# Last GNN stage reworked: bias as a 65th matmul row, and the final layer norm and output stores pipelined by chunk pairs

A Trainium2 kernel in raw Bass, reviewed for correctness before it was run.

## The reference

~~~python
import numpy as np
import jax
import jax.numpy as jnp
def _softmax(x, axis=-1):
    return jax.nn.softmax(x, axis=axis)
def _gelu(x):
    return jax.nn.gelu(x, approximate=True)
def _silu(x):
    return jax.nn.silu(x)
def _sigmoid(x):
    return jax.nn.sigmoid(x)
def _layernorm(x, axis=-1, eps=1e-05):
    m = jnp.mean(x, axis=axis, keepdims=True)
    v = jnp.var(x, axis=axis, keepdims=True)
    return (x - m) / jnp.sqrt(v + eps)
def _scatter_add(tgt, idx, src, axis=0):
    return tgt.at[idx].add(src)
def _segment_sum(src, seg, n):
    return jax.ops.segment_sum(src, seg, n)
kernel_name = 'mk_gnn_resnorm_d2_gnn_r8_4a3621'
def setup_inputs(seed: int=0):
    np.random.seed(seed)
    _w = jnp.asarray
    def _rec_inputs():
        import jax
        import jax.numpy as jnp
        _gk = jax.random.key(seed)
        x = -0.000202 + 1 * jax.random.normal(jax.random.fold_in(_gk, 1), (12500, 64), jnp.float32)
        _s = jax.random.randint(jax.random.fold_in(_gk, 2), (200000,), 0, 12500, jnp.int32)
        _d = jax.random.randint(jax.random.fold_in(_gk, 3), (200000,), 0, 12500, jnp.int32)
        _loop = jnp.arange(12500, dtype=jnp.int32)
        src = jnp.concatenate([_s, _d, _loop])
        dst = jnp.concatenate([_d, _s, _loop])
        _o = jnp.argsort(dst, stable=True)
        src = src[_o]
        dst = dst[_o]
        return (x, src, dst)
    x, src, dst = _rec_inputs()
    def _L0_gnn_setup():
        import jax, jax.numpy as jnp
        import numpy as np
        N_NODES = 12500
        N_EDGES = 150000
        HID = 64
        N_LAYERS = 3
        GAMMA = -0.45
        ZETA = 1.05
        key = jax.random.key(seed)
        ks = jax.random.split(key, 8)
        s = 0.05
        return {'features': jax.random.normal(ks[0], (N_NODES, HID), jnp.float32), 'nb_W': jax.random.normal(ks[1], (N_LAYERS, HID, HID), jnp.float32) * s, 'nb_b': jnp.zeros((N_LAYERS, HID), jnp.float32), 'self_W': jax.random.normal(ks[2], (N_LAYERS, HID, HID), jnp.float32) * s, 'self_b': jnp.zeros((N_LAYERS, HID), jnp.float32), 'att1_W': jax.random.normal(ks[3], (N_LAYERS, 2 * HID, HID), jnp.float32) * s, 'att1_b': jnp.zeros((N_LAYERS, HID), jnp.float32), 'att2_W': jax.random.normal(ks[4], (N_LAYERS, HID, 1), jnp.float32) * s, 'att2_b': jnp.zeros((N_LAYERS, 1), jnp.float32), 'row': jax.random.randint(ks[5], (N_EDGES,), 0, N_NODES, jnp.int32), 'col': jax.random.randint(ks[6], (N_EDGES,), 0, N_NODES, jnp.int32)}
    _L0_gnn_all = _L0_gnn_setup()
    _L0_gnn_in = {k: v for k, v in _L0_gnn_all.items() if k in ('nb_W', 'nb_b', 'self_W', 'self_b', 'att1_W', 'att1_b', 'att2_W', 'att2_b')}
    del _L0_gnn_all
    def _L1_gnn_setup():
        import jax, jax.numpy as jnp
        import numpy as np
        N_NODES = 12500
        N_EDGES = 156250
        D_FEAT = 64
        UNITS = 64
        key = jax.random.key(seed)
        k1, k2, k3 = jax.random.split(key, 3)
        features = jax.random.normal(k1, (N_NODES, D_FEAT), dtype=jnp.float32)
        edge_index = jax.random.randint(k2, (2, N_EDGES), 0, N_NODES, dtype=jnp.int64)
        weight = jax.random.normal(k3, (D_FEAT, UNITS), dtype=jnp.float32) * (1.0 / np.sqrt(D_FEAT))
        bias = jnp.zeros((UNITS,), dtype=jnp.float32)
        return {'features': features, 'edge_index': edge_index, 'weight': weight, 'bias': bias}
    _L1_gnn_all = _L1_gnn_setup()
    _L1_gnn_in = {k: v for k, v in _L1_gnn_all.items() if k in ('weight', 'bias')}
    del _L1_gnn_all
    return {'x': x, 'src': src, 'dst': dst, 'L0_gnn_nb_W': _L0_gnn_in['nb_W'], 'L0_gnn_nb_b': _L0_gnn_in['nb_b'], 'L0_gnn_self_W': _L0_gnn_in['self_W'], 'L0_gnn_self_b': _L0_gnn_in['self_b'], 'L0_gnn_att1_W': _L0_gnn_in['att1_W'], 'L0_gnn_att1_b': _L0_gnn_in['att1_b'], 'L0_gnn_att2_W': _L0_gnn_in['att2_W'], 'L0_gnn_att2_b': _L0_gnn_in['att2_b'], 'L1_gnn_weight': _L1_gnn_in['weight'], 'L1_gnn_bias': _L1_gnn_in['bias']}
def reference(x, src, dst, L0_gnn_nb_W, L0_gnn_nb_b, L0_gnn_self_W, L0_gnn_self_b, L0_gnn_att1_W, L0_gnn_att1_b, L0_gnn_att2_W, L0_gnn_att2_b, L1_gnn_weight, L1_gnn_bias):
    import jax
    import jax.numpy as jnp
    def _L0_gnn_ref(features, nb_W, nb_b, self_W, self_b, att1_W, att1_b, att2_W, att2_b, row, col):
        import jax, jax.numpy as jnp
        import numpy as np
        N_NODES = 12500
        N_EDGES = 150000
        HID = 64
        N_LAYERS = 3
        GAMMA = -0.45
        ZETA = 1.05
        n = features.shape[0]
        x = features
        out = features
        for l in range(N_LAYERS):
            f1 = jax.nn.relu(x[row] @ nb_W[l] + nb_b[l])
            f2 = jax.nn.relu(x[col] @ self_W[l] + self_b[l])
            h = jax.nn.relu(jnp.concatenate([f1, f2], axis=1) @ att1_W[l] + att1_b[l])
            log_alpha = (h @ att2_W[l] + att2_b[l])[:, 0]
            mask = jnp.clip(jax.nn.sigmoid(log_alpha) * (ZETA - GAMMA) + GAMMA, 0.0, 1.0)
            rowsum = jax.ops.segment_sum(mask, row, num_segments=n) + 1e-06
            d_inv_sqrt = jnp.clip(rowsum ** (-0.5), 0.0, 10.0)
            vals = mask * d_inv_sqrt[row] * d_inv_sqrt[col]
            x = jax.ops.segment_sum(vals[:, None] * x[col], row, num_segments=n)
            out = out + x
        return out
    def _L1_gnn_ref(features, edge_index, weight, bias):
        import jax, jax.numpy as jnp
        import numpy as np
        N_NODES = 12500
        N_EDGES = 156250
        D_FEAT = 64
        UNITS = 64
        num_nodes = features.shape[0]
        row = edge_index[0]
        col = edge_index[1]
        ones = jnp.ones(row.shape[0], dtype=features.dtype)
        degrees = jax.ops.segment_sum(ones, row, num_segments=num_nodes)
        deg_inv_sqrt = jnp.power(degrees, -0.5)
        deg_inv_sqrt = jnp.where(jnp.isfinite(deg_inv_sqrt), deg_inv_sqrt, 0.0)
        w = deg_inv_sqrt[row] * deg_inv_sqrt[col]
        msgs = features[col] * w[:, None]
        propagated = jax.ops.segment_sum(msgs, row, num_segments=num_nodes)
        h = propagated @ weight + bias
        return jax.nn.relu(h)
    edge_index = jnp.stack([src, dst])
    x = _layernorm(x + _L0_gnn_ref(x, L0_gnn_nb_W, L0_gnn_nb_b, L0_gnn_self_W, L0_gnn_self_b, L0_gnn_att1_W, L0_gnn_att1_b, L0_gnn_att2_W, L0_gnn_att2_b, src, dst), axis=-1)
    x = _layernorm(x + _L1_gnn_ref(x, edge_index, L1_gnn_weight, L1_gnn_bias), axis=-1)
    return x
_drawn_inputs = setup_inputs
def setup_inputs(seed=0):
    import zlib
    import numpy as np
    out = dict(_drawn_inputs(seed))
    spreads = {'L0_gnn_nb_b': (0.0, 0.8),
     'L0_gnn_self_b': (0.0, 0.8),
     'L0_gnn_att1_b': (0.0, 0.8),
     'L0_gnn_att2_b': (0.0, 0.8),
     'L1_gnn_bias': (0.0, 0.1)}
    factors = {'L0_gnn_nb_W': 8.0, 'L0_gnn_self_W': 8.0, 'L0_gnn_att1_W': 8.0, 'L0_gnn_att2_W': 8.0}
    for name, (base, spread) in spreads.items():
        noise = np.random.default_rng([zlib.crc32(name.encode()), seed]).standard_normal(out[name].shape)
        drawn = base * np.exp(spread * noise) if base else spread * noise
        out[name] = jnp.asarray(drawn.astype(out[name].dtype))
    for name, factor in factors.items():
        out[name] = (out[name] * factor).astype(out[name].dtype)
    return out
~~~

## The kernel before

This version passed the check below.

Parts that the change does not touch are left out, as marked.

~~~python
from contextlib import ExitStack
import concourse.bass as bass
from concourse import mybir
F32 = mybir.dt.float32
BF16 = mybir.dt.bfloat16
F8 = mybir.dt.float8e4
I32 = mybir.dt.int32
U8 = mybir.dt.uint8
ALU = mybir.AluOpType
ACT = mybir.ActivationFunctionType
AX_X = mybir.AxisListType.X
P = 128
C = 64
S = 64
CB = 7
NPL = 3
XP = 4
NG = 7
FB = 12
F = 1 << FB
PB = 7
KEY_BIT = 1 << 28
PAD_KEY = 0x7F000000
GAMMA, ZETA = -0.45, 1.05
EPS = 1e-5
# ... lines 26 to 36 left out
def gnn_kernel(nc, x, src, dst, nb_W, nb_b, self_W, self_b, att1_W, att1_b, att2_W, att2_b,
               l1_W, l1_b, out):
    N = x.shape[0]
    E = src.shape[0]
    L = nb_W.shape[0]
    NB = -(-N // P)
    NP = NB * P
    NF = P * F
    MT = NB // 2
    XT = 1
    XS = XP * S // P
    TT = MT + XT
    MS, TS = MT * P, TT * P
    OHW = TS + MS + TS
    NCH = NB // CB
    PQ_STORES = 2 * NCH
    FULL = N // P
    REST = N - FULL * P
    CUTS = [g * (TT // NG) + min(g, TT % NG) for g in range(NG + 1)]
    GROUPS = [list(range(a, b)) for a, b in zip(CUTS, CUTS[1:])]
    PIECES = ((0, 3), (3, 5), (5, 7))
    FIRST_OF = {a: i for i, (a, b) in enumerate(PIECES)}
    LAST_OF = {b - 1: i for i, (a, b) in enumerate(PIECES)}
    LAST = [b for a, b in PIECES]
    PARTS = [(2 * CUTS[g] * C, min(2 * CUTS[g + 1], NB) * C) for g in range(NG)]
    SHARES = {NG - 1: 2}
    TURNS = []
    while sum(n for _, n in TURNS) < TT:
        k = sum(n for _, n in TURNS)
        TURNS.append((k, min(3 if len(TURNS) % 2 else 4, TT - k)))
    NT = len(TURNS)
    TURNED = [next(j for j, (k, n) in enumerate(TURNS) if k + n >= CUTS[b]) + 1 for a, b in PIECES]
    OR_FROM = {next(j for j, (k, n) in enumerate(TURNS) if k + n > CUTS[a]): i for i, (a, b) in enumerate(PIECES)}
    KINDS = (("oct", 0), ("oct", 1), ("ort", 0), ("ort", 1), ("oct", 2), ("ort", 2))
    LAST_MADE = KINDS[-1]
    OR_AFTER = {("ort", 0): 0, ("ort", 1): 1, ("oct", 2): 2}
    TURNS_LATE = 12
    ROUNDS = -(-(E // S + NB) // XP)
    SLOW = ROUNDS * NB
    NC1 = NB + 1
    CHUNKS = [range(c, min(c + 33, NC1)) for c in range(0, NC1, 33)]
    ROUND2 = [range(c, min(c + 28, NC1)) for c in range(0, NC1, 28)]
    LO_PARTS = [(cs[0] * S, min(cs[-1] + 1, NB) * S) for cs in CHUNKS] + [(MS, TS)]
    LO_STORES = 2 * len(CHUNKS) + 1
    LANES = max(n for n in range(1, P + 1) if E % n == 0)
    LANE_PARTS = ((0, LANES // 16 * 16), (LANES // 16 * 16, LANES))
    T = E // LANES
    UNIT = 256
    UNITS = -(-T // UNIT)
    W = UNITS * UNIT
    assert NB % (2 * CB) == 0 and NB < P and NP > N and E <= NF - P and CUTS[NG - 1] < MT and C == S == P // 2
    assert NP < 1 << 14 and UNITS == 13 and F == 16 * UNIT
    with ExitStack() as ctx:
        def sb(name, shape, dt=F32):
            return ctx.enter_context(nc.sbuf_tensor(name, shape, dt))
        def sem(name):
            return ctx.enter_context(nc.semaphore(name))
# ... lines 94 to 122 left out
        A = [tab_f[:, a * F:(a + 1) * F] for a in range(2)]
        TR = [o.bitcast(F32)[:, 0:F] for o in oh]
# ... lines 125 to 153 left out
        XR = XT * P
# ... lines 155 to 157 left out
        PER = len(CHUNKS[0]) * C
# ... lines 159 to 175 left out
        assert yv_at + 3 * 512 <= TS
        plb = sb("plb", [P, NPL * C], BF16)
        xg = sb("xg", [P, XT * C])
        ixb = sb("ixb", [P, XT], I32)
        lg = sb("lg", [P, TT])
        sg = sb("sg", [P, TT])
        st_m = sb("st_m", [P, TT])
        mk = sb("mk", [P, TT, NPL + 1])
        mk_upper = mk[:].rearrange("p k l -> p (k l)").bitcast(BF16).rearrange("p (k l h) -> p k l h", l=NPL + 1, h=2)[:, :, :, 1]
        w1 = mk[0:C].rearrange("p k l -> p (k l)")[:, 0:C]
        b1 = mk[:].rearrange("p k l -> p (k l)")[:, C:2 * C]
        s_fld = sb("s_fld", [P, 6 * XS])
        p_all = planes[:].bitcast(BF16)[:, 0:NB * NPL * C]
        xs = extra[:, 0:2 * CB * C].rearrange("p (s n) -> p s n", s=2)
        xT = extra[0:C, 896:896 + CB * P]
        feat = extra[:, 1792:1792 + CB * P]
        pf = extra[:, 2688:2688 + 2 * CB * C].rearrange("p (s n) -> p s n", s=2)
        e_all = extra[:, 0:NB * C]
        rests = {"first": extra, "edges": mask_all, "segments": planes}
        def rest_of(where, i):
            a, b = PARTS[i]
            return rests[where][:, i % 3 * 1024:i % 3 * 1024 + b - a]
        def plane(pl, i):
            a, b = PARTS[i]
            return tab[:, pl * NB * C + a:pl * NB * C + b]
        wcat = sb("wcat", [C, P])
        bd = sb("bd", [P, P])
        bcat = sb("bcat", [P, 1])
# ... lines 204 to 223 left out
        banks = [ctx.enter_context(nc.psum_tensor(f"bank{i}", [P, 512], F32)) for i in range(8)]
        z_banks, sum_bank = banks[0:7], banks[7]
        sorted_d = nc.dram_tensor("sorted_keys", [NF // C, C], F32, kind="Internal").ap()
        sorted_flat = sorted_d.rearrange("r c -> (r c)").rearrange("(n o) -> n o", o=1)
        lo_d = nc.dram_tensor("slot_rows_cols", [NB, (TS + MS) // 4], I32, kind="Internal").ap()
        oh_d = nc.dram_tensor("one_hots", [NB, P, OHW // 4], F32, kind="Internal").ap()
        p_d = nc.dram_tensor("p_planes", [NB, P, NPL * C], BF16, kind="Internal").ap()
        q_d = nc.dram_tensor("q_table", [NP, C], F32, kind="Internal").ap()
        xd_d = nc.dram_tensor("xd_table", [NP, C], F32, kind="Internal").ap()
        srow_d = nc.dram_tensor("slow_rows", [SLOW, XP * S], F32, kind="Internal").ap()
        scol_d = nc.dram_tensor("slow_cols", [SLOW, XP * S], I32, kind="Internal").ap()
        sprow_d = nc.dram_tensor("slow_global_rows", [SLOW, XP * S], I32, kind="Internal").ap()
        smask_d = nc.dram_tensor("slow_masks", [SLOW, P * XS], F32, kind="Internal").ap()
# ... lines 237 to 315 left out
        s_xin = sem("slow_rows_in")
        w1_in = sem("last_weights_in")
        xcolT_ps = sem("xcolT_in_psum")
        colx_ready = sem("colx_ready")
        slow_dma = sem("slow_gathers")
        s_v = sem("slow_vector")
        s_p = sem("slow_tensor")
        s_a = sem("slow_scalar")
        s_out = sem("slow_out")
        out_ready = sem("out_ready")
        out_done = sem("out_done")
        block = ctx.enter_context(nc.Block())
        SORT_T = list(range(FB + 1, FB + PB + 1))
        F_TILES = [[8 * q + i if i < 8 else 16 + 8 * q + i - 8 for i in range(16)] for q in range(2)]
        HALVES = ((0, 4), (4, CB - 4))
        view = "p (b c) -> p b c"
        x3, w3, t3, e3 = (a.rearrange(view, c=C) for a in (x_cur[:], work[:, 0:NB * C], total[:], e_all))
        def table(d):
            return d.rearrange("(b p) c -> p b c", p=P)
        def tiles(a):
# ... lines 336 to 352 left out
        SLOT_FREE = [7, 5, 6, 8, 9, 10, 11]
        SLOW_V, SLOW_MASK = 11, 7
# ... lines 355 to 367 left out
        def over_rows(eng, t0, n0, body):
            body(value(eng, t0), value(eng, n0), 0, False)
            with eng.Fori(0, NB - 1) as i:
                body(eng.snap(t0 + 1 + i), eng.snap(n0 + 1 + i), eng.snap(i + 1), True)
        def over_slow(eng, n_slow, first, body):
            with eng.Fori(0, n_slow) as i:
                at = eng.snap(i)
                body(eng.snap(first * n_slow + at), at, eng.snap(at % NB, min_val=0, max_val=NB - 1))
        @block.sync
        def _(sp):
            sp.sem_inc(xd_out, 16)
            for to, given in ((row_i, src), (col_i, dst)):
                for a, b in LANE_PARTS:
                    sp.dma_start(to[a:b, :], given.rearrange("(p t) -> p t", t=T)[a:b, :]).then_inc(edges_in, 16)
            sp.wait_ge(bd_zero, 2)
            sp.dma_start(x3[:, 0:FULL, :], table(x[0:FULL * P, :])).then_inc(x_in, 16)
            sp.dma_start(x3[0:REST, FULL, :], x[FULL * P:N, :]).then_inc(x_in, 16)
            loads = [
                (wcat_all[:, :, 0:C], nb_W.rearrange("l i o -> i l o")),
# ... lines 387 to 393 left out
            for to, given in loads:
                sp.dma_start(to, given).then_inc(weights_in, 16)
            for l in range(L):
                sp.dma_start(bcat_all[0:C, l:l + 1], nb_b[l].rearrange("(c o) -> c o", o=1)).then_inc(weights_in, 16)
# ... lines 398 to 519 left out
            def slow_loads(layer, first, edges):
                def tile(q, at, b):
                    wait_alone(sp, s_v, q * SLOW_V + 1)
                    row = bass.ds(at, 1)
                    def fields(d):
# ... lines 525 to 527 left out
                    if edges:
                        sp.dma_start(s_ix[:, 1, :], fields(sprow_d)).then_inc(s_in, 16)
                        wait_alone(sp, s_v, q * SLOW_V + 1 + SLOW_MASK)
                        sp.dma_start(smask_d[row, :].rearrange("o (p j) -> (o p) j", j=XS), s_mask).then_inc(s_out, 16)
                        wait_alone(sp, s_out, layer * n_slow * 16 + at * 16 + 16)
                    else:
                        sp.dma_start(s_mask, smask_d[row, :].rearrange("o (p j) -> (o p) j", j=XS)).then_inc(s_in, 16)
                over_slow(sp, n_slow, first, tile)
            def layer(l, first):
# ... lines 537 to 543 left out
                wait_alone(sp, rows_ready, l * (2 * NG) + 2 * NG)
                sp.dma_start(table(xd_d), w3).then_inc(xd_out, 16)
                if first:
                    for kind in KINDS:
                        sp.wait_ge(made_out[kind], NB * 16)
                    for i in range(3):
                        sp.wait_ge(or_out[i], NB * 16 + 16)
                segment_loads(l * (2 * NB) + NB, l)
                slow_loads(l, l * 2 + 1, False)
            layer(0, True)
            with sp.Fori(0, L - 1) as i:
                layer(sp.snap(i + 1), False)
            sp.wait_ge(rows_ready, (2 * L + 1) * NG)
            sp.dma_start(table(xd_d), w3).then_inc(xd_out, 16)
            segment_loads(L * 2 * NB, L)
            sp.wait_ge(or_done, L * (2 * NB) + NB + 1)
            sp.dma_start(w1, l1_W).then_inc(w1_in, 16)
            sp.dma_start(b1, l1_b.partition_broadcast(P)).then_inc(w1_in, 16)
            slow_loads(L, 2 * L, False)
            sp.wait_ge(out_ready, 1)
            sp.dma_start(table(out[0:FULL * P, :]), w3[:, 0:FULL, :]).then_inc(out_done, 16)
            sp.dma_start(out[FULL * P:N, :], w3[0:REST, FULL, :]).then_inc(out_done, 16)
            sp.wait_ge(out_done, 32)
        @block.gpsimd
        def _(pool):
            nc.gpsimd.memset(x3[:, FULL:NB, :], 0.0).then_inc(bd_zero, 1)
            nc.gpsimd.memset(bd_all[:], 0.0).then_inc(bd_zero, 1)
            nc.gpsimd.memset(mk[:], 1.0)
            nc.gpsimd.memset(s_m4[:, :, 0:NPL], 0.0)
            nc.gpsimd.memset(s_m4[:, :, NPL:], 1.0)
            nc.gpsimd.memset(ident[:], 1.0).then_inc(const_ready, 1)
            nc.gpsimd.iota(iota_bf[:], [[1, P]], base=0, channel_multiplier=0, allow_small_or_imprecise_dtypes=True)
            nc.gpsimd.iota(iota_p[:], [[1, 1]], base=0, channel_multiplier=1, allow_small_or_imprecise_dtypes=True)
# ... lines 577 to 584 left out
            pool.wait_ge(const_ready, 2)
            nc.gpsimd.tensor_copy(ident[:], ident_bf).then_inc(const_ready, 1)
            def gather(to, table_d, index, done):
                nc.gpsimd.indirect_dma_start(out=to, out_offset=None, in_=table_d,
                                             in_offset=bass.IndirectOffsetOnAxis(ap=index, axis=0)).then_inc(done, 16)
            def landed(count, here):
                pool.wait_ge(slow_dma, count)
# ... lines 592 to 624 left out
            def gathers_for_edges(layer, first):
                def block_of_rows(t, n, R, late):
                    for k in range(XT):
                        gather_extra(t, k, q_d)
                    if not late and not first:
                        nc.gpsimd.tensor_tensor(total[:], total[:], x_cur[:], ALU.add).then_inc(total_added, 1)
                over_rows(pool, layer * (2 * NB), layer * NB, block_of_rows)
            def low_planes(t0, layer):
# ... lines 633 to 638 left out
                def block_of_rows(t, m, R, late):
                    for g, ts in enumerate(GROUPS):
# ... lines 641 to 646 left out
                        nc.gpsimd.tensor_tensor(tiles(yrl[:, 2, a * C:b * C]), tiles(yrl[:, 1, a * C:b * C]), upper[:, 1, a:b, :],
                                                ALU.subtract).then_inc(low_ready, 1)
                over_rows(pool, t0, layer * NB, block_of_rows)
            def slow_gathers(first, edges):
# ... lines 651 to 659 left out
            def layer(l, first):
                if not first:
                    wait_alone(pool, layer_w, l + 1)
                    with pool.Fori(0, NCH // 2) as j:
                        c0 = pool.snap(j * 2)
                        H = pool.snap((l * NCH + c0) * 2)
                        for s in range(2):
                            pool.wait_ge(xT_ps, H + 2 * s + 2)
                            nc.gpsimd.tensor_copy(xs[:, s, :], x_cur[:, bass.ds((c0 + s) * (CB * C), CB * C)]).then_inc(xs_ready, 1)
                wait_alone(pool, pq_out, l * (PQ_STORES * 16) + PQ_STORES * 16)
                gathers_for_edges(l, first)
                slow_gathers(l * 2, True)
                wait_alone(pool, xd_out, l * 16 + 32)
                low_planes(l * (2 * NB) + NB, l)
                slow_gathers(l * 2 + 1, False)
            layer(0, True)
            with pool.Fori(0, L - 1) as i:
                layer(pool.snap(i + 1), False)
            pool.wait_ge(xd_out, L * 16 + 32)
            low_planes(L * 2 * NB, L)
            slow_gathers(2 * L, False)
        @block.scalar
        def _(act):
            for i in range(3):
                act.sem_inc(or_out[i], 16)
            act.sem_inc(xT_ready, 2)
            act.sem_inc(f_ready, 2)
            n = 0
            for k in SORT_T:
                for way in range(2):
                    for q in range(2):
                        for b in range(4):
                            n += 1
                            act.wait_ge(turn_ps, n)
                            if way == 0:
                                to = TR[0][:, q * 2048 + b * 512:q * 2048 + (b + 1) * 512]
                            else:
                                f0 = F_TILES[q][4 * b]
                                to = A[0][:, f0 * P:(f0 + 4) * P]
                            nc.scalar.copy(to, banks[4 * q + b][:]).then_inc(turned, 1)
            def x_transposed(H, h):
                first, n = HALVES[h]
                act.wait_ge(xT_ps, H + h + 3)
                act.wait_ge(f_ps, H + h + 1)
                nc.scalar.copy(xT[:, first * P:(first + n) * P], banks[h][0:C, 0:n * P]).then_inc(xT_ready, 1)
            def node_stage(l):
                wait_alone(act, layer_w, l + 1)
                nc.scalar.activation(warm[:], a2b[:], ACT.Sigmoid)
                with act.Fori(0, NCH) as j:
                    H = act.snap((l * NCH + j) * 2)
                    for h in range(2):
                        x_transposed(H, h)
                    for h, (first_b, n) in enumerate(HALVES):
                        act.wait_ge(f_ps, H + h + 3)
                        act.wait_ge(pq_ps, H + h + 1)
                        nc.scalar.activation(feat[:, first_b * P:(first_b + n) * P], banks[2 + h][:, 0:n * P], ACT.Relu,
                                             bias=bcat[:, 0:1]).then_inc(f_ready, 1)
            node_stage(0)
            act.wait_ge(ctl_ready, 1)
            n_slow = act.value_load(ctl[0:1, 1:2], min_val=1, max_val=SLOW)
            def casts(k, where):
                for i in range(NG + 1):
                    if i < NG:
                        a, b = PARTS[i]
                        wait_alone(act, rows_ready, value(act, k * NG + i + 1))
                        nc.scalar.copy(plane(0, i), work[:, a:b]).then_inc(high_cast, 1)
                    if i:
                        wait_alone(act, rest_ready, value(act, k * NG + i))
                        nc.scalar.copy(plane(1, i - 1), rest_of(where, i - 1)).then_inc(mid_cast, 1)
            def root(r):
                wait_alone(act, root_in, r)
                nc.scalar.activation(nodeB[:], nodeA[:], ACT.Sqrt).then_inc(root_done, 1)
            def indices(t, R):
                wait_alone(act, z_used, t * NG + NG)
                nc.scalar.copy(ixb[:], colx[:, bass.ds(R * XT, XT)]).then_inc(ix_ready, 1)
            def sigmoids(layer, first):
                def sigmoid(n):
# ... lines 737 to 752 left out
                def turned_one_hots(t, js):
                    for j in js:
# ... lines 755 to 759 left out
                        wait_alone(act, turn_one_hots, t * NT + j + 1)
                        nc.scalar.copy(orr[:, k * P:(k + n) * P], turn_to(j)[:, 0:n * P], saturate=False).then_inc(or_made, 1)
                def row_planes(t, R):
                    wait_alone(act, z_ps, t * NG + NG)
                    nc.scalar.copy(plb[:], p_all[:, bass.ds(R * (NPL * C), NPL * C)]).then_inc(pl_ready, 1)
                def block_of_rows(t, n, R, late):
                    row_planes(t, R)
# ... lines 767 to 786 left out
            def high_planes(t0, layer):
                def block_of_rows(t, m, R, late):
                    indices(t, R)
                    for g, ts in enumerate(GROUPS):
                        a, b = ts[0], ts[-1] + 1
                        wait_alone(act, y_ready, m * NG + g + 1)
                        if g == NG - 1:
                            wait_alone(act, y_extra, m + 1)
                        nc.scalar.copy(tiles(z_banks[g][:, 0:(b - a) * C]), upper[:, 0, a:b, :]).then_inc(high_ps, 1)
                over_rows(act, t0, layer * NB, block_of_rows)
            def slow_sigmoids(layer):
                def tile(q, at, b):
                    wait_alone(act, s_v, q * SLOW_V + 1 + 5)
                    nc.scalar.activation(s_sg, s_lg, ACT.Sigmoid, bias=a2b[:, 0:1]).then_inc(s_a, 1)
                over_slow(act, n_slow, layer * 2, tile)
            def layer(l, first):
# ... lines 803 to 809 left out
                if first:
                    nc.scalar.mul(total[:], x_cur[:], 2.0).then_inc(total_added, 1)
                slow_sigmoids(l)
                root(l + 1)
                casts(l * 2 + 1, "segments")
                high_planes(l * (2 * NB) + NB, l)
            layer(0, True)
            with act.Fori(0, L - 1) as i:
                layer(act.snap(i + 1), False)
            for r in range(2):
                root(L + 1 + r)
            casts(2 * L, "segments")
            high_planes(L * 2 * NB, L)
            with act.Fori(0, NCH) as j:
                H = act.snap((j + L * NCH) * 2)
                for h in range(2):
                    x_transposed(H, h)
            root(L + 3)
        @block.tensor
        def _(pe):
            pe.sem_inc(xT_ps, 2)
            pe.sem_inc(f_ps, 2)
            pe.sem_inc(pq_ps, 2)
            pe.sem_inc(z_ps, NG)
            pe.sem_inc(sc_ps, NG)
            pe.sem_inc(rs_ps, 1)
            pe.wait_ge(const_ready, 3)
            n = 0
            for k in SORT_T:
                final = (k - FB) % 2
                for way in range(2):
                    for q in range(2):
                        pe.wait_ge(sv, plan[k, "in"] if way == 0 else plan[k, "t", q])
                        for b in range(4):
                            if n >= 8:
                                pe.wait_ge(turned, n - 7)
                            for j in range(4):
# ... lines 847 to 852 left out
                                mm = pe.transpose(banks[4 * q + b][:, j * P:(j + 1) * P], given, ident[:])
                            mm.then_inc(turn_ps, 1)
                            n += 1
            pe.wait_ge(turned, n)
            for i, cs in enumerate(ROUND2):
                pe.wait_ge(run_found, i + 1)
                if i >= 2:
                    pe.wait_ge(round2_used, i - 1)
                for j, c in enumerate(cs):
                    at = j % 7 * (C + 1)
                    mm = pe.matmul(banks[4 * (i % 2) + j // 7][0:NB, at:at + C + 1], bounds[:, c * NB:(c + 1) * NB], g2x,
                                   start=True, stop=True)
                mm.then_inc(round2_ps, 1)
            def transpose_x(H, s):
                wait_alone(pe, xs_ready, H // 2 + 1)
                for h, (first, n) in enumerate(HALVES):
                    wait_alone(pe, xT_ready, H + h + 1)
                    for b in range(n):
                        mm = pe.transpose(banks[h][0:C, b * P:(b + 1) * P],
                                          xs[:, s, (first + b) * C:(first + b + 1) * C], ident[:])
                    mm.then_inc(xT_ps, 1)
            def node_stage(l):
                wait_alone(pe, layer_w, l + 1)
                def features(H):
                    for h, (b0, n) in enumerate(HALVES):
                        pe.wait_ge(xT_ready, H + h + 3)
                        pe.wait_ge(f_ready, H + h + 1)
                        pe.matmul(banks[2 + h][:, 0:n * P], wcat[:], xT[:, b0 * P:(b0 + n) * P],
                                  start=True, stop=True).then_inc(f_ps, 1)
                def halves_of_hidden(H):
                    for h, (b0, n) in enumerate(HALVES):
                        pe.wait_ge(f_ready, H + h + 3)
                        pe.wait_ge(pq_read, H + h + 1)
                        for b in range(n):
                            mm = pe.matmul(banks[4 + h][:, b * P:(b + 1) * P], feat[:, (b0 + b) * P:(b0 + b + 1) * P],
                                           bd[:], start=True, stop=True)
                        mm.then_inc(pq_ps, 1)
                with pe.Fori(0, NCH // 2) as j:
                    H = pe.snap((l * NCH + j * 2) * 2)
                    transpose_x(H, 0)
                    features(H)
                    transpose_x(H + 2, 1)
                    halves_of_hidden(H)
                    features(H + 2)
                    halves_of_hidden(H + 2)
            node_stage(0)
            pe.wait_ge(pos_ready, 1)
            pe.transpose(banks[3][0:1, 0:NB], missing, ident[0:NB, 0:NB]).then_inc(most_ps, 1)
            pe.wait_ge(lo_ready, len(LO_PARTS))
            for k in range(XT):
                mm = pe.transpose(banks[2][:, k * NB:(k + 1) * NB], xcol[:, k * P:(k + 1) * P], ident[0:NB, 0:NB])
            mm.then_inc(xcolT_ps, 1)
            pe.wait_ge(ctl_ready, 1)
            n_slow = pe.value_load(ctl[0:1, 1:2], min_val=1, max_val=SLOW)
# ... lines 907 to 929 left out
            def edges_of(layer, first):
                def cols_of(t, g):
                    mm = cols(t, g, first)
                    if g in LAST_OF:
                        mm.then_inc(q_done, 1)
                def rows(n, g):
                    if g == 0:
                        wait_alone(pe, pl_ready, n + 1)
# ... lines 938 to 943 left out
                    for i, k in enumerate(GROUPS[g]):
                        for pl in range(NPL):
                            mm = pe.matmul(bank[:, i * C:(i + 1) * C], ort[:, k * P:(k + 1) * P],
                                           plb[:, pl * C:(pl + 1) * C], start=False, stop=True, skip_group_check=True)
                    mm.then_inc(z_ps, 1)
                def turn(t, j):
                    if j >= 2:
                        wait_alone(pe, or_made, t * NT + j - 1)
                    elif j == 1:
                        wait_alone(pe, or_done, t + 1)
                    k, n = TURNS[j]
                    for i in range(n):
                        mm = pe.matmul(turn_to(j)[:, i * P:(i + 1) * P], ort[:, (k + i) * P:(k + i + 1) * P], ident_bf,
                                       start=True, stop=True, skip_group_check=True)
                    mm.then_inc(turn_one_hots, 1)
                def row_sums(n, t):
                    wait_alone(pe, mk_ready, n + 1)
                    wait_alone(pe, or_done, t + 1)
                    if first:
                        wait_alone(pe, or_made, t * NT + NT)
# ... lines 964 to 1021 left out
            def slow_edges(layer):
                def tile(q, at, b):
                    wait_alone(pe, s_v, q * SLOW_V + 1 + 10)
                    for k in range(XS):
                        mm = pe.matmul(banks[0][:, 0:NPL + 1], s_or32[:, k * P:(k + 1) * P], s_m4[:, k, :],
                                       start=(k == 0), stop=(k == XS - 1))
                    mm.then_inc(s_p, 1)
                over_slow(pe, n_slow, layer * 2, tile)
            def segment_sums(t0, layer, k):
                def scatter(t, m, g):
                    if g == 0:
                        wait_alone(pe, or_done, t + 1)
                    if g in FIRST_OF:
                        wait_alone(pe, or_in[FIRST_OF[g]], (t - NB) * 16 + 16)
                    wait_alone(pe, low_ready, m * NG + g + 1)
                    for k in GROUPS[g]:
                        for lo in (0, S):
                            mm = pe.matmul(sum_bank[lo:lo + S, 0:NPL * C], orr[:, k * P + lo:k * P + lo + S], upper[:, :, k, :],
                                           start=(k == 0), stop=(k == TT - 1))
                    mm.then_inc(sc_ps, 1)
                AT_ONCE = 3
                def block_of_rows(t, m, R, late):
# ... lines 1044 to 1055 left out
            def slow_segments(layer, first):
                def tile(q, at, b):
                    wait_alone(pe, s_v, q * SLOW_V + 1 + 3)
                    for k in range(XS):
                        mm = pe.matmul(banks[0][:, 0:C], s_or32[:, k * P:(k + 1) * P], s_h[:, k * C:(k + 1) * C],
                                       start=(k == 0), stop=(k == XS - 1))
                    mm.then_inc(s_p, 1)
                over_slow(pe, n_slow, first, tile)
            def layer(l, first):
# ... lines 1065 to 1067 left out
                slow_edges(l)
                segment_sums(l * (2 * NB) + NB, l, l * 2 + 1)
                slow_segments(l, l * 2 + 1)
            layer(0, True)
            with pe.Fori(0, L - 1) as i:
                layer(pe.snap(i + 1), False)
            segment_sums(L * 2 * NB, L, 2 * L)
            slow_segments(L, 2 * L)
            pe.wait_ge(w1_in, 32)
            with pe.Fori(0, NCH // 2) as j:
                H = pe.snap((j * 2 + L * NCH) * 2)
                for s in range(2):
                    transpose_x(H + 2 * s, s)
                    for h, (first, n) in enumerate(HALVES):
                        pe.wait_ge(xT_ready, H + 2 * s + h + 3)
                        pe.wait_ge(pq_read, H + 2 * s + h + 1)
                        for b in range(n):
                            mm = pe.matmul(banks[2 + h][:, b * C:(b + 1) * C], xT[:, (first + b) * P:(first + b + 1) * P],
                                           w1, start=True, stop=True)
                        mm.then_inc(f_ps, 1)
        @block.vector
        def _(dve):
            v = nc.vector
            st = Steps(sv)
            sh_r, sh_l, band, bor = ALU.logical_shift_right, ALU.logical_shift_left, ALU.bitwise_and, ALU.bitwise_or
            st.done(v.memset(A[0].bitcast(I32), PAD_KEY))
            dve.wait_ge(edges_in, 64)
# ... lines 1095 to 1116 left out
            assert st.n == 7, st.n
            def free_stage(to, given, s):
                g = given.rearrange("p (m t s) -> p m t s", t=2, s=s)
                o = to.rearrange("p (m t s) -> p m t s", t=2, s=s)
                a, b = g[:, :, 0, :], g[:, :, 1, :]
                st.done(v.tensor_tensor(o[:, :, 0, :], a, b, ALU.min))
                st.done(v.tensor_tensor(o[:, :, 1, :], a, b, ALU.max))
            def runs_stage(to, given, s, run, n, rising):
                for d in range(2):
                    g, o = (x[:, 0:n * run].rearrange("p (r m t s) -> p r m t s", r=n, t=2, s=s)[:, d::2]
# ... lines 1127 to 1129 left out
                    st.done(v.tensor_tensor(o[:, :, :, 1, :], g[:, :, :, 0, :], g[:, :, :, 1, :], ALU.max if up else ALU.min))
            def units(a, first, n, step=1):
                return A[a][:, first * UNIT:(first + n) * UNIT].rearrange("p (n u) -> p n u", u=UNIT)[:, ::step, :]
            def rising_pair(low_to, high_to, low, high):
                st.done(v.tensor_tensor(low_to, low, high, ALU.min))
                st.done(v.tensor_tensor(high_to, low, high, ALU.max))
            def falling_half(to, given, s):
                g, o = (x[:, 0:F // 2].rearrange("p (m t s) -> p m t s", t=2, s=s) for x in (given, to))
                st.done(v.tensor_tensor(o[:, :, 0, :], g[:, :, 0, :], g[:, :, 1, :], ALU.max))
                st.done(v.tensor_tensor(o[:, :, 1, :], g[:, :, 0, :], g[:, :, 1, :], ALU.min))
            def rising_rest(to, given, s):
                g, o = (x[:, F // 2:W].rearrange("p (m t s) -> p m t s", t=2, s=s) for x in (given, to))
                st.done(v.tensor_tensor(o[:, :, 0, :], g[:, :, 0, :], g[:, :, 1, :], ALU.min))
# ... lines 1143 to 1283 left out
            def nodes_of(l, first, pairs):
                with dve.Fori(0, len(pairs)) as j:
                    c0 = dve.snap((j + pairs[0]) * 2)
                    H = dve.snap((l * NCH + c0) * 2)
# ... lines 1288 to 1462 left out
            X_STEPS = 19
# ... lines 1464 to 1672 left out
            NODE_STEPS = 16
            def layer(l, first):
                ns = Steps(nv, l * NODE_STEPS)
                if not first:
                    layer_weights(l)
                    nodes_of(l, False, range(NCH // 2))
                    wait_alone(dve, plane_steps, (l + 1) * (NCH * 4))
                    dve.sem_inc(q_ready, 1)
                    planes_of(l * 2, "edges")
# ... lines 1682 to 1687 left out
                dve.sem_inc(root_in, 1)
                wait_alone(dve, root_done, l + 1)
                ns.done(v.reciprocal(dinv[:], nodeB[:]))
                ns.wait(dve)
# ... lines 1692 to 1711 left out
            dve.wait_ge(xd_out, L * 16 + 16)
            def layer_norm(to3, z3, centered3, tmp3, r):
                ns.done(v.tensor_reduce(nodeA[:], z3, AX_X, ALU.add))
                ns.wait(dve)
# ... lines 1716 to 1725 left out
                dve.sem_inc(root_in, 1)
                dve.wait_ge(root_done, r)
                ns.done(v.reciprocal(nodeA[:], nodeB[:]))
                ns.wait(dve)
# ... lines 1730 to 1734 left out
            dve.sem_inc(root_in, 1)
            dve.wait_ge(root_done, L + 2)
            ns.done(v.reciprocal(nodeA[:], nodeB[:]))
            ns.wait(dve)
            ns.done(v.scalar_tensor_tensor(dinv[:], rs[:, :, NPL], 1.0, nodeA[:], ALU.min, ALU.mult))
            ns.done(v.memset(mask_all[:], 1.0))
            ns.wait(dve)
            scaled_table(2 * L)
            segment_sums(L * 2 * NB, L, total)
            slow_segments(2 * L, total, False)
            dve.wait_ge(xd_out, L * 16 + 32)
            dve.wait_ge(w1_in, 32)
            ns.done(v.tensor_tensor(w3, t3, per_node(dinv[:]), ALU.mult))
            ns.wait(dve)
            with dve.Fori(0, NCH // 2) as j:
                c0 = dve.snap(j * 2)
                H = dve.snap((c0 + L * NCH) * 2)
                for s in range(2):
                    dve.wait_ge(xT_ps, H + 2 * s + 2)
                    v.tensor_copy(xs[:, s, :], work[:, bass.ds((c0 + s) * (CB * C), CB * C)]).then_inc(xs_ready, 1)
                for s in range(2):
                    for h, (first, n) in enumerate(HALVES):
                        dve.wait_ge(f_ps, H + 2 * s + h + 3)
                        v.tensor_tensor(total[:, bass.ds((c0 + s) * (CB * C) + first * C, n * C)].rearrange(view, c=C),
                                        banks[2 + h][:, 0:n * C].rearrange(view, c=C),
                                        b1.unsqueeze(1).to_broadcast([P, n, C]), ALU.add).then_inc(pq_read, 1)
            dve.wait_ge(pq_read, (L + 1) * NCH * 2 + 2)
            ns.done(v.scalar_tensor_tensor(total[:], total[:], 0.0, x_cur[:], ALU.max, ALU.add))
            ns.wait(dve)
            layer_norm(w3, t3, w3, e3, L + 3)
            dve.sem_inc(out_ready, 1)
_INS = ['x', 'src', 'dst', 'L0_gnn_nb_W', 'L0_gnn_nb_b', 'L0_gnn_self_W', 'L0_gnn_self_b', 'L0_gnn_att1_W',
        'L0_gnn_att1_b', 'L0_gnn_att2_W', 'L0_gnn_att2_b', 'L1_gnn_weight', 'L1_gnn_bias']
def kernel(**inputs):
    import numpy as np
    import concourse.bacc as bacc
    from concourse.bass_utils import run_bass_kernel_spmd
    nc = bacc.Bacc("TRN2", target_bir_lowering=False, num_devices=1)
    arrays, args = {}, []
    for name in _INS:
        a = np.ascontiguousarray(inputs[name])
        arrays[f"in_{name}"] = a
        args.append(nc.dram_tensor(f"in_{name}", a.shape, mybir.dt.from_np(a.dtype), kind="ExternalInput").ap())
    out = nc.dram_tensor("out_0", inputs['x'].shape, F32, kind="ExternalOutput").ap()
# ... lines 1779 to 1782 left out
~~~

## The change

The last stage used to run in whole-tensor steps: scale all rows, project, add the bias, apply the residual, normalise everything, then store. This version folds the bias into the projection with a row of ones in `xT1` and a 65th row in `w1`, and loads the weights before the last segment pass. It then processes the 14 chunks as seven pairs. GpSimd scales and squares, ScalarE evacuates transposes and takes roots, VectorE normalises, and Sync stores each pair while later pairs are still being computed.

~~~diff
--- before.py
+++ after.py
@@ -70,8 +70,9 @@
     KINDS = (("oct", 0), ("oct", 1), ("ort", 0), ("ort", 1), ("oct", 2), ("ort", 2))
     LAST_MADE = KINDS[-1]
     OR_AFTER = {("ort", 0): 0, ("ort", 1): 1, ("oct", 2): 2}
     TURNS_LATE = 12
+    NORM_STEPS = 11
     ROUNDS = -(-(E // S + NB) // XP)
     SLOW = ROUNDS * NB
     NC1 = NB + 1
     CHUNKS = [range(c, min(c + 33, NC1)) for c in range(0, NC1, 33)]
@@ -181,17 +182,19 @@
         sg = sb("sg", [P, TT])
         st_m = sb("st_m", [P, TT])
         mk = sb("mk", [P, TT, NPL + 1])
         mk_upper = mk[:].rearrange("p k l -> p (k l)").bitcast(BF16).rearrange("p (k l h) -> p k l h", l=NPL + 1, h=2)[:, :, :, 1]
-        w1 = mk[0:C].rearrange("p k l -> p (k l)")[:, 0:C]
-        b1 = mk[:].rearrange("p k l -> p (k l)")[:, C:2 * C]
+        w1 = mk[0:C + 1].rearrange("p k l -> p (k l)")[:, 0:C]
         s_fld = sb("s_fld", [P, 6 * XS])
         p_all = planes[:].bitcast(BF16)[:, 0:NB * NPL * C]
         xs = extra[:, 0:2 * CB * C].rearrange("p (s n) -> p s n", s=2)
         xT = extra[0:C, 896:896 + CB * P]
         feat = extra[:, 1792:1792 + CB * P]
         pf = extra[:, 2688:2688 + 2 * CB * C].rearrange("p (s n) -> p s n", s=2)
         e_all = extra[:, 0:NB * C]
+        xT1 = extra[0:C + 1, 0:CB * P]
+        xs1 = extra[:, OHW // 4:OHW // 4 + 2 * CB * C].rearrange("p (s n) -> p s n", s=2)
+        assert CB * P <= TS // 4 and OHW // 4 + 2 * CB * C <= TS
         rests = {"first": extra, "edges": mask_all, "segments": planes}
         def rest_of(where, i):
             a, b = PARTS[i]
             return rests[where][:, i % 3 * 1024:i % 3 * 1024 + b - a]
@@ -321,8 +324,11 @@
         s_v = sem("slow_vector")
         s_p = sem("slow_tensor")
         s_a = sem("slow_scalar")
         s_out = sem("slow_out")
+        ones_ready = sem("bias_row_of_ones")
+        norm_steps = sem("last_norm_steps")
+        squared = sem("squared_rows")
         out_ready = sem("out_ready")
         out_done = sem("out_done")
         block = ctx.enter_context(nc.Block())
         SORT_T = list(range(FB + 1, FB + PB + 1))
@@ -554,17 +560,23 @@
             with sp.Fori(0, L - 1) as i:
                 layer(sp.snap(i + 1), False)
             sp.wait_ge(rows_ready, (2 * L + 1) * NG)
             sp.dma_start(table(xd_d), w3).then_inc(xd_out, 16)
+            sp.dma_start(w1[0:C, :], l1_W).then_inc(w1_in, 16)
+            sp.dma_start(w1[C:C + 1, :], l1_b.rearrange("(o c) -> o c", o=1)).then_inc(w1_in, 16)
             segment_loads(L * 2 * NB, L)
-            sp.wait_ge(or_done, L * (2 * NB) + NB + 1)
-            sp.dma_start(w1, l1_W).then_inc(w1_in, 16)
-            sp.dma_start(b1, l1_b.partition_broadcast(P)).then_inc(w1_in, 16)
             slow_loads(L, 2 * L, False)
-            sp.wait_ge(out_ready, 1)
-            sp.dma_start(table(out[0:FULL * P, :]), w3[:, 0:FULL, :]).then_inc(out_done, 16)
+            last = NCH // 2 - 1
+            rows = 2 * CB * P
+            with sp.Fori(0, last) as j:
+                wait_alone(sp, out_ready, j * 2 + 2)
+                at = sp.snap(j)
+                sp.dma_start(table(out[bass.ds(at * rows, rows), :]),
+                             work[:, bass.ds(at * (2 * CB * C), 2 * CB * C)].rearrange(view, c=C)).then_inc(out_done, 16)
+            sp.wait_ge(out_ready, NCH)
+            sp.dma_start(table(out[last * rows:FULL * P, :]), w3[:, last * (2 * CB):FULL, :]).then_inc(out_done, 16)
             sp.dma_start(out[FULL * P:N, :], w3[0:REST, FULL, :]).then_inc(out_done, 16)
-            sp.wait_ge(out_done, 32)
+            sp.wait_ge(out_done, last * 16 + 32)
         @block.gpsimd
         def _(pool):
             nc.gpsimd.memset(x3[:, FULL:NB, :], 0.0).then_inc(bd_zero, 1)
             nc.gpsimd.memset(bd_all[:], 0.0).then_inc(bd_zero, 1)
@@ -674,11 +686,31 @@
                 slow_gathers(l * 2 + 1, False)
             layer(0, True)
             with pool.Fori(0, L - 1) as i:
                 layer(pool.snap(i + 1), False)
+            pool.wait_ge(root_in, L + 2)
+            nc.gpsimd.memset(xT1[C:C + 1, :], 1.0).then_inc(ones_ready, 1)
+            pool.wait_ge(ones_ready, 1)
             pool.wait_ge(xd_out, L * 16 + 32)
             low_planes(L * 2 * NB, L)
             slow_gathers(2 * L, False)
+            def last_rows(pair):
+                for s in range(2):
+                    c = value(pool, pair * 2 + s)
+                    wait_alone(pool, xT_ps, value(pool, pair * 4 + (L * NCH * 2 + 2 * s + 2)))
+                    nc.gpsimd.tensor_tensor(xs1[:, s, :].rearrange(view, c=C), total[:, bass.ds(c * (CB * C), CB * C)].rearrange(view, c=C),
+                                            dinv[:, bass.ds(c * CB, CB)].unsqueeze(2).to_broadcast([P, CB, C]),
+                                            ALU.mult).then_inc(xs_ready, 1)
+            def square(pair):
+                at = bass.ds(value(pool, pair * (2 * CB * C)), CB * C)
+                wait_alone(pool, norm_steps, value(pool, pair * NORM_STEPS + 5))
+                nc.gpsimd.tensor_tensor(work[:, at], total[:, at], total[:, at], ALU.mult).then_inc(squared, 1)
+            wait_alone(pool, s_v, pool.snap(n_slow * ((2 * L + 1) * SLOW_V) + 1))
+            last_rows(0)
+            with pool.Fori(0, NCH // 2 - 1) as j:
+                last_rows(pool.snap(j + 1))
+                square(pool.snap(j))
+            square(NCH // 2 - 1)
         @block.scalar
         def _(act):
             for i in range(3):
                 act.sem_inc(or_out[i], 16)
@@ -696,20 +728,20 @@
                             else:
                                 f0 = F_TILES[q][4 * b]
                                 to = A[0][:, f0 * P:(f0 + 4) * P]
                             nc.scalar.copy(to, banks[4 * q + b][:]).then_inc(turned, 1)
-            def x_transposed(H, h):
+            def x_transposed(H, h, to):
                 first, n = HALVES[h]
                 act.wait_ge(xT_ps, H + h + 3)
                 act.wait_ge(f_ps, H + h + 1)
-                nc.scalar.copy(xT[:, first * P:(first + n) * P], banks[h][0:C, 0:n * P]).then_inc(xT_ready, 1)
+                nc.scalar.copy(to[0:C, first * P:(first + n) * P], banks[h][0:C, 0:n * P]).then_inc(xT_ready, 1)
             def node_stage(l):
                 wait_alone(act, layer_w, l + 1)
                 nc.scalar.activation(warm[:], a2b[:], ACT.Sigmoid)
                 with act.Fori(0, NCH) as j:
                     H = act.snap((l * NCH + j) * 2)
                     for h in range(2):
-                        x_transposed(H, h)
+                        x_transposed(H, h, xT)
                     for h, (first_b, n) in enumerate(HALVES):
                         act.wait_ge(f_ps, H + h + 3)
                         act.wait_ge(pq_ps, H + h + 1)
                         nc.scalar.activation(feat[:, first_b * P:(first_b + n) * P], banks[2 + h][:, 0:n * P], ACT.Relu,
@@ -819,13 +851,23 @@
             for r in range(2):
                 root(L + 1 + r)
             casts(2 * L, "segments")
             high_planes(L * 2 * NB, L)
-            with act.Fori(0, NCH) as j:
-                H = act.snap((j + L * NCH) * 2)
-                for h in range(2):
-                    x_transposed(H, h)
-            root(L + 3)
+            def last_transposed(pair):
+                for s in range(2):
+                    H = value(act, pair * 4 + (L * NCH * 2 + 2 * s))
+                    for h in range(2):
+                        x_transposed(H, h, xT1)
+            def last_roots(pair):
+                for k, s in enumerate((1, 0)):
+                    at = bass.ds(value(act, pair * (2 * CB) + s * CB), CB)
+                    wait_alone(act, root_in, value(act, pair * 2 + (L + 3 + k)))
+                    nc.scalar.activation(nodeB[:, at], nodeA[:, at], ACT.Sqrt).then_inc(root_done, 1)
+            last_transposed(0)
+            with act.Fori(0, NCH // 2 - 1) as j:
+                last_transposed(act.snap(j + 1))
+                last_roots(act.snap(j))
+            last_roots(NCH // 2 - 1)
         @block.tensor
         def _(pe):
             pe.sem_inc(xT_ps, 2)
             pe.sem_inc(f_ps, 2)
@@ -862,9 +904,9 @@
                     at = j % 7 * (C + 1)
                     mm = pe.matmul(banks[4 * (i % 2) + j // 7][0:NB, at:at + C + 1], bounds[:, c * NB:(c + 1) * NB], g2x,
                                    start=True, stop=True)
                 mm.then_inc(round2_ps, 1)
-            def transpose_x(H, s):
+            def transpose_x(H, s, xs):
                 wait_alone(pe, xs_ready, H // 2 + 1)
                 for h, (first, n) in enumerate(HALVES):
                     wait_alone(pe, xT_ready, H + h + 1)
                     for b in range(n):
@@ -888,11 +930,11 @@
                                            bd[:], start=True, stop=True)
                         mm.then_inc(pq_ps, 1)
                 with pe.Fori(0, NCH // 2) as j:
                     H = pe.snap((l * NCH + j * 2) * 2)
-                    transpose_x(H, 0)
+                    transpose_x(H, 0, xs)
                     features(H)
-                    transpose_x(H + 2, 1)
+                    transpose_x(H + 2, 1, xs)
                     halves_of_hidden(H)
                     features(H + 2)
                     halves_of_hidden(H + 2)
             node_stage(0)
@@ -1073,17 +1115,18 @@
                 layer(pe.snap(i + 1), False)
             segment_sums(L * 2 * NB, L, 2 * L)
             slow_segments(L, 2 * L)
             pe.wait_ge(w1_in, 32)
+            pe.wait_ge(ones_ready, 1)
             with pe.Fori(0, NCH // 2) as j:
                 H = pe.snap((j * 2 + L * NCH) * 2)
                 for s in range(2):
-                    transpose_x(H + 2 * s, s)
+                    transpose_x(H + 2 * s, s, xs1)
                     for h, (first, n) in enumerate(HALVES):
                         pe.wait_ge(xT_ready, H + 2 * s + h + 3)
                         pe.wait_ge(pq_read, H + 2 * s + h + 1)
                         for b in range(n):
-                            mm = pe.matmul(banks[2 + h][:, b * C:(b + 1) * C], xT[:, (first + b) * P:(first + b + 1) * P],
+                            mm = pe.matmul(banks[2 + h][:, b * C:(b + 1) * C], xT1[:, (first + b) * P:(first + b + 1) * P],
                                            w1, start=True, stop=True)
                         mm.then_inc(f_ps, 1)
         @block.vector
         def _(dve):
@@ -1742,28 +1785,51 @@
             scaled_table(2 * L)
             segment_sums(L * 2 * NB, L, total)
             slow_segments(2 * L, total, False)
             dve.wait_ge(xd_out, L * 16 + 32)
-            dve.wait_ge(w1_in, 32)
-            ns.done(v.tensor_tensor(w3, t3, per_node(dinv[:]), ALU.mult))
-            ns.wait(dve)
             with dve.Fori(0, NCH // 2) as j:
-                c0 = dve.snap(j * 2)
-                H = dve.snap((c0 + L * NCH) * 2)
-                for s in range(2):
-                    dve.wait_ge(xT_ps, H + 2 * s + 2)
-                    v.tensor_copy(xs[:, s, :], work[:, bass.ds((c0 + s) * (CB * C), CB * C)]).then_inc(xs_ready, 1)
+                H = dve.snap((j * 2 + L * NCH) * 2)
+                step = [dve.snap(j * NORM_STEPS + k) for k in range(NORM_STEPS + 1)]
+                r0 = dve.snap(j * 2 + (L + 3))
+                r1 = dve.snap(j * 2 + (L + 4))
+                rows = [bass.ds(dve.snap(j * (2 * CB * C) + s * (CB * C)), CB * C) for s in range(2)]
+                nodes = [bass.ds(dve.snap(j * (2 * CB) + s * CB), CB) for s in range(2)]
+                z, sq = ([a[:, rows[s]].rearrange(view, c=C) for s in range(2)] for a in (total, work))
+                stat, dev = ([a[:, nodes[s]] for s in range(2)] for a in (nodeA, nodeB))
+                whole = [P, CB, C]
                 for s in range(2):
                     for h, (first, n) in enumerate(HALVES):
                         dve.wait_ge(f_ps, H + 2 * s + h + 3)
-                        v.tensor_tensor(total[:, bass.ds((c0 + s) * (CB * C) + first * C, n * C)].rearrange(view, c=C),
-                                        banks[2 + h][:, 0:n * C].rearrange(view, c=C),
-                                        b1.unsqueeze(1).to_broadcast([P, n, C]), ALU.add).then_inc(pq_read, 1)
-            dve.wait_ge(pq_read, (L + 1) * NCH * 2 + 2)
-            ns.done(v.scalar_tensor_tensor(total[:], total[:], 0.0, x_cur[:], ALU.max, ALU.add))
-            ns.wait(dve)
-            layer_norm(w3, t3, w3, e3, L + 3)
-            dve.sem_inc(out_ready, 1)
+                        part = bass.ds(dve.snap(j * (2 * CB * C) + (s * CB + first) * C), n * C)
+                        v.scalar_tensor_tensor(total[:, part], banks[2 + h][:, 0:n * C], 0.0, x_cur[:, part],
+                                               ALU.max, ALU.add).then_inc(pq_read, 1)
+                for s in range(2):
+                    dve.wait_ge(pq_read, H + 2 * s + 4)
+                    v.tensor_reduce(stat[s], z[s], AX_X, ALU.add).then_inc(norm_steps, 1)
+                for s in range(2):
+                    wait_alone(dve, norm_steps, step[1 + s])
+                    v.tensor_scalar(stat[s], stat[s], 1.0 / C, None, ALU.mult).then_inc(norm_steps, 1)
+                for s in range(2):
+                    wait_alone(dve, norm_steps, step[3 + s])
+                    v.tensor_tensor(z[s], z[s], stat[s].unsqueeze(2).to_broadcast(whole), ALU.subtract).then_inc(norm_steps, 1)
+                wait_alone(dve, norm_steps, step[6])
+                v.tensor_tensor(sq[1], z[1], z[1], ALU.mult).then_inc(norm_steps, 1)
+                wait_alone(dve, norm_steps, step[7])
+                v.tensor_reduce(stat[1], sq[1], AX_X, ALU.add).then_inc(norm_steps, 1)
+                wait_alone(dve, squared, dve.snap(j + 1))
+                v.tensor_reduce(stat[0], sq[0], AX_X, ALU.add).then_inc(norm_steps, 1)
+                wait_alone(dve, norm_steps, step[8])
+                v.tensor_scalar(stat[1], stat[1], 1.0 / C, EPS, ALU.mult, ALU.add).then_inc(root_in, 1)
+                wait_alone(dve, norm_steps, step[9])
+                v.tensor_scalar(stat[0], stat[0], 1.0 / C, EPS, ALU.mult, ALU.add).then_inc(root_in, 1)
+                wait_alone(dve, root_done, r0)
+                v.reciprocal(stat[1], dev[1]).then_inc(norm_steps, 1)
+                wait_alone(dve, root_done, r1)
+                v.reciprocal(stat[0], dev[0]).then_inc(norm_steps, 1)
+                wait_alone(dve, norm_steps, step[10])
+                v.tensor_tensor(sq[1], z[1], stat[1].unsqueeze(2).to_broadcast(whole), ALU.mult).then_inc(out_ready, 1)
+                wait_alone(dve, norm_steps, step[11])
+                v.tensor_tensor(sq[0], z[0], stat[0].unsqueeze(2).to_broadcast(whole), ALU.mult).then_inc(out_ready, 1)
 _INS = ['x', 'src', 'dst', 'L0_gnn_nb_W', 'L0_gnn_nb_b', 'L0_gnn_self_W', 'L0_gnn_self_b', 'L0_gnn_att1_W',
         'L0_gnn_att1_b', 'L0_gnn_att2_W', 'L0_gnn_att2_b', 'L1_gnn_weight', 'L1_gnn_bias']
 def kernel(**inputs):
     import numpy as np
~~~

## The check

The check is the build for the chip, then a run in the instruction-level simulator with its race detector on. The run must end, and the outputs must be finite and agree with the reference within bounds. The ways it can end:

A. it passes
B. a data race: two accesses to the same memory (SBUF, PSUM or DRAM) that nothing orders, a PSUM bank conflict among them
C. a semaphore race: a wait that different increments can meet, or an increment or clear that is not ordered with a wait and can change what the wait sees
D. deadlock or hang: instructions wait on each other for ever, whether the build finds the cycle, the simulator stops, or the run times out
E. NaN or inf turns up in an output or on the way
F. wrong values: finite, but they differ from the reference by more than the check allows
G. a read of memory that was never written or still holds another tile's data, or an access out of bounds
H. the build refuses the kernel: no space, an operand or instruction that the hardware rules do not allow, or a check of the builder such as low-precision accumulation
I. the chip stops the program with an error

## The review, before the run

The constants are NB=98, NCH=14, CB=7, L=3, TS=6400, OHW//4=4768. Write G for the global chunk index, so `H + 2*s` is 2G.

**Deadlock over the new engine orders.** ACT runs `last_transposed(j + 1)` before `last_roots(j)`, and Pool runs `last_rows(j + 1)` before `square(j)`.
- ACT must copy chunk 2j+3. That needs its transpose and the f_ps of chunk 2j+2, whose matmul needs the pq_read of chunk 2j+1.
- VectorE gives that pq_read in pair j's first loop, before its norm waits. Only the matmul of chunk 2j+3 needs pair j+1.
- Pool's s=1 wait needs chunk 2j+2 transposed, which is also reachable by then. There is no cycle, and the last pair is peeled on both engines.

**Inherited counts.**
- xT_ps, f_ps and xT_ready visibly start at 2. The old final wait implies the same for pq_read.
- Pool's `pair * 4 + (L * NCH * 2 + 2 * s + 2)` is 2G+2, meaning chunk G-1 is transposed, so the `xs1` slot is free.
- `H + 2 * s + 4` on pq_read means both halves of chunk G are written.

**norm_steps.** Per pair there are 2 sums, 2 means, 2 subtractions, 1 square, 2 sums and 2 reciprocals. That is 11, equal to `NORM_STEPS`.
- Pool's +5 is exactly the subtraction of s=0.
- `step[6]` through `step[11]` each match their producer.

**Roots.** The first `root_in` of a pair belongs to s=1, and ACT iterates `(1, 0)`. `r0` and `r1` match. The two columns of nodeA and nodeB are disjoint, so ACT's read does not meet VectorE's other write.

**work and total.**
- Pool writes `sq[0]` after its `xd_out` wait and the s_v wait. VectorE waits on `squared` before reading it.
- The final products wait for the sums that read the old squares.
- Pool reads `total` for later pairs in columns VectorE is not writing. For the same chunk, xs_ready, the matmul and f_ps order the overwrite.

**Start of the stage.** Pool waits for `n_slow * ((2 * L + 1) * SLOW_V) + 1`. Tiles start at `q * SLOW_V + 1` and there are (2L+1)·n_slow of them, so this is the end of the last tile. `total`, `dinv` and the old contents of `extra` are settled by then.

**PSUM.** PE and ACT share banks 0 and 1, and PE and VectorE share banks 2 and 3. Both pairs are guarded by semaphore. Each projection is one start=True matmul on its own columns, so nothing is left accumulating.

**Shapes.** K=65 from partition 0 is legal. The ones row and the bias row both sit at partition 64. Chunk 13 ends at block 98 and column 6272.

**Output.** Six stores of 1792 rows end at 10752. Blocks 84 to 96 end at 12416, and 84 more rows end at 12500. The out_done total is 6·16+32, as waited.

**w1 loaded early.** `mk` last serves the edge passes through `row_sums`. The `rows_ready` wait for table 2L comes after those sums were consumed. The dropped or_done wait looks redundant unless hidden code reads `mk` in a segment pass.

**Ones row: least trust.** `xT1[C:C + 1, :]` is set after `root_in` reaches L+2, while the last segment pass still has to run.
- The earlier norm's scratch `e3` is finished by then.
- The row occupies columns 0 to 895 of `extra`, inside the first TS//4=1600.
- `slot_rows_cols` puts rows first. That suggests the layout `ort`, `oct`, `orr`, and only `ort` is idle in a segment pass.
- If `orr` came first, the DMA would race with the memset. If a slow-path buffer lay there, the bias multiplier would be lost and the values wrong.
- The new assert agrees with the safe layout, but the allocation lines are not shown.

**Builder.** VectorE keeps about two dozen snapped values live in the loop, a small register risk. The dynamic slices resemble existing ones.

**Numerics.** The arithmetic is the same except that the bias is added in the fp32 accumulation. Padding rows stay finite because of EPS.

Chances: A 0.72, B 0.09, C 0.02, D 0.03, E 0.01, F 0.06, G 0.02, H 0.04, I 0.01.

Forecast: A.

## The result

The version passed the check. It also gave the right result on a Trainium2 chip.

## Why

No run with a part left out is shown. The pass says that the whole set of orders was sufficient in this run; which of them are necessary is read from the code and not run.

**Running one pair ahead without a cycle.** ACT puts `last_transposed(act.snap(j + 1))` before `last_roots(act.snap(j))`, and Pool puts `last_rows(pool.snap(j + 1))` before `square(pool.snap(j))`.
- VectorE, in pair j, issues its four `pq_read` increments first and only later waits for `squared` and `root_done`.
- ACT's second chunk of that lead, 2j+3, waits for `f_ps` of chunk 2j+2. That matmul waits for `pq_read` of chunk 2j+1, which is already given in pair j.
- Pool's second chunk waits for chunk 2j+2 to be transposed, which is reached earlier still.

A lead of two pairs would close a cycle. Pool would need chunk 2j+4 transposed before squaring pair j. On PE the matmul of chunk 2j+3 stands before those transposes, and it needs `pq_read` of chunk 2j+2. VectorE gives that in pair j+1, behind its wait for pair j's `squared`. This variant was not run.

**Eleven steps a pair.** The `norm_steps` increments come in this order:
- two sums reach 2, two means reach 4, two subtractions reach 6;
- the square of half 1 reaches 7, the two sums of squares reach 9, the two reciprocals reach 11.

Pool's `pair * NORM_STEPS + 5` is therefore the subtraction of half 0. With 4 in its place, Pool could read `total` while VectorE is still subtracting the mean. With a larger `NORM_STEPS`, the waits of every pair after the first would be off; with a smaller one the list `step` would have no entry 11.

**Swapped halves.** VectorE sends `root_in` for `stat[1]` first, and ACT walks `enumerate((1, 0))`. Walking (0, 1) would make ACT take the root of half 0 on the signal of half 1.

**Two writers of `work`.** Pool squares half 0 and VectorE squares half 1. `wait_alone(dve, squared, dve.snap(j + 1))` stands before the sum over `sq[0]`. The final product overwrites `sq[0]` only after `step[11]`, which follows that sum. Sync stores a pair only at `j * 2 + 2`, when both halves are written. Without the `squared` wait, VectorE could read columns that Pool has not finished writing.

**Entry into the stage.** Pool waits for `s_v` at `n_slow * ((2 * L + 1) * SLOW_V) + 1`, the count after the last of the 2L+1 slow passes. Its first `xs_ready` comes after that, and PE's first transpose waits for `xs_ready`. So the change of use of `total`, of the part of `extra` that `xs1` takes, and of bank 0 hangs on this one wait.

**Reuse inside the stage.** `xs1` is held by the `xT_ps` wait, `xT1` by `f_ps`, banks 0 and 1 by `xT_ready`, and banks 2 and 3 by `pq_read`. With G the global chunk index, the waits are 2G+2 on Pool and 2G+h+1 on ACT and PE. The semaphores start at 2 (for `pq_read` this is inferred from the old final wait), so each wait means that the chunk before is done with.

**The bias row.** `w1` now has 65 partitions. Row 64 holds the bias and meets row 64 of `xT1`, which holds ones. ACT's copy goes to `to[0:C, ...]`, so the ones survive every chunk. PE waits for `w1_in` at 32 and for `ones_ready`.

**Stores.** Six stores of 1792 rows, one of 13 blocks and one of 84 rows give 12500 rows. The `out_done` total is 6·16 + 32.

**Not settled.** The lines that lay out `extra` are left out. That columns 0 to 895 of partition 64 are idle in the last segment pass is supported by `assert CB * P <= TS // 4 ...` and by a clean run. That `mk` has no reader left when `rows_ready` lets the early load of `w1` go is supported by the clean run; its hidden readers are not printed.

## On a chip

The simulator pass by itself does not show how a chip's real timing treats PSUM banks and Pool's eight cores; the Trainium skill's pages on PSUM and GPSIMD say that a bank touched by two engines at once in one 32-partition quadrant gives an error and can give wrong data, and that consecutive Pool instructions are no barrier between cores. Here a run on a Trainium2 chip also gave the right result, though one right run does not exclude an order that holds only by timing.

## The review in hindsight

The forecast was right. The deciding step was the deadlock trace: "VectorE gives that pq_read in pair j's first loop, before its norm waits." It limits how far ACT and Pool may run ahead; by the code, a lead one pair longer would deadlock. The count of eleven `norm_steps` and the match of `r0` and `r1` with `(1, 0)` closed the next two risks with numbers.

One part is thin. "Both pairs are guarded by semaphore" closes PSUM without a line or a count. The handover of the banks from the last slow pass to the first transpose is not walked. The code has the answer in Pool's `s_v` wait followed by `xs_ready`.

The ones row was named as least trusted and left partly open, which was fair: the printed lines support it indirectly, chiefly through an assert and a tensor name.

## What to carry to other kernels

When a serial tail becomes a pipeline, place each engine's lead in code order and find the first wait that needs a later trip of an engine which is itself waiting for this one; a lead that reaches that wait deadlocks, and a shorter lead still needs its buffers and counts checked. Count the increments of a shared step semaphore over one trip and match every wait to its producer, above all where two halves are handled in swapped order. When scratch memory gets a value early, look for every earlier access that may still be in flight and every later writer of those exact partitions and columns up to the last read.
